# A change to a kernel

A Trainium2 kernel in raw Bass. Each change is traced through the code before it is run; then its result is given, and at the end why.

## The inputs

From the reference program:

~~~python
kernel_name = 'mk_gnn_resnorm_d4_gnn_r32_65c6c1'
~~~

The reference program's inputs, by name, type and shape:

~~~text
x: float32 [3125, 128]
src: int32 [53125]
dst: int32 [53125]
edge_attr_9: float32 [53125, 9]
edge_weight: float32 [53125]
L0_gnn_W_in: float32 [128, 128]
L0_gnn_b_in: float32 [128]
L0_gnn_Wq: float32 [128, 128]
L0_gnn_bq: float32 [128]
L0_gnn_Wk: float32 [128, 128]
L0_gnn_bk: float32 [128]
L0_gnn_Wv: float32 [128, 128]
L0_gnn_bv: float32 [128]
L2_gnn_W: float32 [128, 128]
L2_gnn_att_src: float32 [4, 32]
L2_gnn_att_dst: float32 [4, 32]
L2_gnn_bias: float32 [128]
L2_gnn_gamma: float32 [128]
L2_gnn_beta: float32 [128]
L3_gnn_w0: float32 [32, 1, 32]
L3_gnn_w1: float32 [32, 1, 32]
L3_gnn_w2: float32 [32, 1, 32]
L3_gnn_w3: float32 [32, 1, 32]
L3_gnn_w4: float32 [32, 1, 32]
~~~

## The kernel

This version passes the check below. Parts that the changes do not touch are left out, as marked.

~~~python
import numpy as np
import concourse.bass as bass
from concourse import mybir
from contextlib import ExitStack
F32 = mybir.dt.float32
I32 = mybir.dt.int32
BF16 = mybir.dt.bfloat16
ALU = mybir.AluOpType
ACT = mybir.ActivationFunctionType
AX = mybir.AxisListType.X
P = 128
N = 3125
E = 53125
D = 128
G = 4
GE = G * P
NG = 2 * -(-E // (2 * GE))
EP = NG * GE
TN = -(-N // P)
NC = TN * P
TW = TN + 1
NP = TW * P
TX = 28
assert TX >= TW and TX % 8 == 4
PAD_DST = NC - 1
MASK = 1.0e30
# ... lines 27 to 33 stand in the diff
    def __init__(self, nc, name):
        self.nc, self.name, self.stack, self.sems = nc, name, ExitStack(), []
    def __enter__(self):
        return self
    def __exit__(self, *error):
        closed = self.stack.__exit__(*error)
        if self.sems:
            self.nc.clear_and_free_semaphores(self.sems)
            self.nc.all_engine_barrier()
        return closed
    def sb(self, name, shape, dtype=F32):
        return self.stack.enter_context(self.nc.sbuf_tensor(f"{self.name}_{name}", shape, dtype))
# ... lines 46 to 51 left out
    def sem(self, name):
        self.sems.append(self.nc.alloc_semaphore(name=f"{self.name}_{name}"))
        return self.sems[-1]
    def block(self):
        return self.stack.enter_context(self.nc.Block())
def bc(ap, axis, n):
    shape = list(ap.shape)
    return ap.unsqueeze(axis).to_broadcast(shape[:axis] + [n] + shape[axis:])
def prepare(nc, d, c, zeros, fill):
    with Stage(nc, "prep") as s:
# ... lines 62 to 64 left out
        brk = s.sb("brk", [P, EP // P])
        key = s.sb("key", [P, EP // P])
        w = s.sb("w", [P, NG * G])
        end = s.sb("end", [1, 1])
        iota_i = s.sb("iota_i", [P, P], I32)
        pid_i = s.sb("pid_i", [P, 1], I32)
        loaded, zeroed, made, iotas, ones, moved, brk_ready, key_ready, stored = (
            s.sem(n) for n in ("loaded", "zeroed", "made", "iotas", "ones", "moved", "brk_ready", "key_ready",
                               "stored"))
# ... lines 74 to 84 stand in the diff
            sp.dma_start(d.brk[EP:EP + 1].rearrange("(p r) -> p r", p=1), end[:]).then_inc(stored, 16)
            sp.wait_ge(brk_ready, 1)
            sp.dma_start(d.brk[0:EP].rearrange("(p c) -> p c", p=P), brk[:]).then_inc(stored, 16)
            sp.wait_ge(key_ready, 1)
            sp.dma_start(d.key.rearrange("(p c) -> p c", p=P), key[:]).then_inc(stored, 16)
            sp.wait_ge(loaded, 96)
            sp.wait_ge(stored, 16 * 4)
# ... lines 92 to 98 stand in the diff
            nc.gpsimd.memset(c.lower[:], 1.0).then_inc(ones, 1)
            nc.gpsimd.iota(iota_i[:], pattern=[[1, P]], base=0, channel_multiplier=0).then_inc(iotas, 1)
            nc.gpsimd.iota(pid_i[:], pattern=[[0, 1]], base=0, channel_multiplier=1).then_inc(iotas, 1)
            pool.wait_ge(ones, 2)
            nc.gpsimd.affine_select(out=c.ident[:], in_=c.ident[:], compare_op=ALU.is_equal, fill=0.0,
                                    base=0, pattern=[[-1, P]], channel_multiplier=1).then_inc(made, 1)
            nc.gpsimd.affine_select(out=c.lower[:], in_=c.lower[:], compare_op=ALU.is_ge, fill=0.0,
                                    base=0, pattern=[[-1, P]], channel_multiplier=1).then_inc(made, 1)
            pool.wait_ge(made, 2)
        @block.vector
        def _(dve):
            nc.vector.memset(zeros[:], 0.0).then_inc(zeroed, 1)
            nc.vector.memset(end[:], -MASK).then_inc(zeroed, 1)
# ... lines 112 to 114 left out
            dve.wait_ge(loaded, 96)
            nc.vector.tensor_tensor(brk[:], prv[:], cur[:], ALU.subtract).then_inc(moved, 1)
            dve.wait_ge(moved, 3)
            nc.vector.tensor_scalar(c.trash[:], c.pid[:], float(TRASH), None, ALU.add).then_inc(moved, 1)
            nc.vector.tensor_scalar(brk[:], brk[:], MASK, None, ALU.mult).then_inc(brk_ready, 1)
            nc.vector.scalar_tensor_tensor(key[:], cur[:], float(NC), src[:], ALU.mult,
                                           ALU.add).then_inc(key_ready, 1)
# ... lines 122 to 127 left out
def node_tables(nc, c, s, loads, fix, w_row, stores, hidden=None, b_row=None, beside=None):
# ... lines 129 to 132 left out
    ht = [s.sb(f"ht{b}", [P, Q, P]) for b in two]
    rows = [s.sb(f"rows{b}", [P, Q, width]) for b in two]
# ... lines 135 to 137 left out
    loaded, cleared, weights, chained, staged, transposed, xt_ready, hid, ht_ready, multiplied, rows_ready = (
        s.sem(n) for n in ("loaded", "cleared", "weights", "chained", "staged", "transposed", "xt_ready", "hid",
                           "ht_ready", "multiplied", "rows_ready"))
    stored = [s.sem(f"stored{b}") for b in two]
    block = s.block()
    pairs = TX // Q // 2
    def quads(engine, quad):
        with engine.Fori(0, pairs) as i:
            for b in two:
                quad(i * 2 + b, i, b)
        quad(2 * pairs, pairs, 0)
    @block.sync
    def _(sp):
        sp.wait_ge(cleared, 1)
        for tile, source in loads:
            sp.dma_start(tile, source).then_inc(loaded, 16)
        if beside:
            beside(sp, "first")
        def store(q, i, b):
            sp.wait_ge(rows_ready, q * Q + 2 * Q)
            for table, a, z in stores:
                sp.dma_start(table[bass.ds(q * (Q * P), Q * P), :].rearrange("(t p) f -> p t f", p=P),
                             rows[b][:, :, a:z]).then_inc(stored[b], 16)
            if beside:
                beside(sp, "rows", q)
        quads(sp, store)
        for b in two:
            sp.wait_ge(stored[b], 16 * len(stores) * (pairs + 2 - b))
        if beside:
            beside(sp, "last")
    @block.vector
    def _(dve):
        count = [0]
        def chain(instruction):
            count[0] += 1
            instruction.then_inc(chained, 1)
            dve.wait_ge(chained, count[0])
        def stage(q, b):
            nc.vector.tensor_copy(xs[b][:], c.x[:, bass.ds(q * Q, Q), :]).then_inc(staged, 1)
        def out(q, i, b):
            dve.wait_ge(stored[b], (i + 1) * (16 * len(stores)))
            for t in tiles:
                dve.wait_ge(multiplied, q * Q + (t + 1))
                if b_row is None:
                    nc.vector.tensor_copy(rows[b][:, t, :], p_rows[t][:]).then_inc(rows_ready, 1)
                else:
                    nc.vector.tensor_tensor(rows[b][:, t, :], p_rows[t][:], b_row[:],
                                            ALU.add).then_inc(rows_ready, 1)
        def quad(q, i, b):
            if not isinstance(q, int):
# ... lines 188 to 192 left out
        dve.wait_ge(loaded, 16 * len(loads))
# ... lines 194 to 199 left out
        quads(dve, quad)
    @block.scalar
    def _(act):
        def quad(q, i, b):
            act.wait_ge(transposed, q + 2)
            nc.scalar.copy(xt[b][:], p_xt[b][:]).then_inc(xt_ready, 1)
            if hidden:
                act.wait_ge(hid, q + 1)
                nc.scalar.activation(ht[b][:], p_ht[b][:], ACT.Identity, bias=hidden[1][:]).then_inc(ht_ready, 1)
        act.wait_ge(weights, 1)
        quads(act, quad)
    @block.tensor
    def _(pe):
# ... lines 213 to 217 left out
        def quad(q, i, b):
            if not isinstance(q, int):
# ... lines 220 to 223 left out
                pe.wait_ge(ht_ready, q + 1)
            for t in tiles:
                pe.wait_ge(rows_ready, q * Q + (t + 1))
                nc.tensor.matmul(p_rows[t][:], (ht if hidden else xt)[b][:, t, :], w_row[:], start=True,
                                 stop=True).then_inc(multiplied, 1)
        pe.wait_ge(weights, 1)
        pe.sem_inc(transposed, 1)
        transpose(0, 0)
        quads(pe, quad)
# ... lines 233 to 239 stand in the diff
        w_qkv = s.sb("w_qkv", [P, 3 * D])
        b_qkv = s.sb("b_qkv", [P, 3 * D])
        loads = [(w_in[:], d.W_in), (b_in[:], d.b_in.rearrange("(p o) -> p o", o=1))]
        for n, (w, b) in enumerate(((d.Wq, d.bq), (d.Wk, d.bk), (d.Wv, d.bv))):
            loads += [(w_qkv[:, n * D:(n + 1) * D], w), (b_qkv[:, n * D:(n + 1) * D], bc(b, 0, P))]
        def finish(chain):
# ... lines 246 to 259 stand in the diff
    H, HD = 4, 32
    with Stage(nc, "gatw") as s:
        w = s.sb("w", [P, D])
        b0 = s.sb("b0", [P, 1])
        heads = s.sb("heads", [P, D + 2 * H])
        loads = [(w[:], d.W2)]
        for n, att in enumerate((d.att_src, d.att_dst)):
            for h in range(H):
                col = D + n * H + h
# ... lines 269 to 273 left out
        node_tables(nc, c, s, loads, Fix(clear, lambda chain: None), heads,
                    [(d.xw_rows, 0, D + H), (d.dst_rows, D + H, D + 2 * H)], (w, b0))
U = 32
TPW = D + 7 * U
def tensor_tables(nc, d, c):
# ... lines 279 to 281 left out
    with Stage(nc, "tpw") as s:
# ... lines 283 to 286 left out
        for i in range(3):
            comp = slice(U + i, P, 3)
            loads += [(v2[comp, i, :], d.w[2]), (sV[comp, 0, i, :], d.w[3]), (sV[comp, 1, i, :], d.w[4])]
        def clear(chain):
            chain(nc.vector.memset(w[:], 0.0))
            chain(nc.vector.memset(v2[:], 0.0))
        def finish(chain):
            chain(nc.vector.tensor_scalar(w[:, 0:U], w[:, 0:U], scale[0], None, ALU.mult))
            chain(nc.vector.tensor_scalar(w[:, U:D].rearrange("p (w i) -> p i w", i=3), v2[:], scale[2], None,
                                          ALU.mult))
            chain(nc.vector.tensor_scalar(sU, sU, scale[1], None, ALU.mult))
            for n in range(2):
                chain(nc.vector.tensor_scalar(sV[:, n], sV[:, n], scale[3 + n], None, ALU.mult))
# ... lines 300 to 306 stand in the diff
    with engine.Fori(first, last) as turn:
        for place in range(RING):
            slot(turn, place)
    for g in range(last * RING, NG + behind):
        slot(g // RING, g % RING)
def later(turn, place, k):
    return turn + (place + k) // RING, (place + k) % RING
def read_bases(engine, c, registers, g):
    engine.reg_load(registers, c.bases[0:1, bass.ds(g * G, G)])
# ... lines 316 to 322 stand in the diff
    with Stage(nc, name) as s:
        ring = range(RING)
        cols = [s.sb(f"cols{b}", [P, 4 * G], I32) for b in ring]
        dst_row = [s.sb(f"dst_row{b}", [P, GE], I32) for b in ring]
        brk_row = [s.sb(f"brk_row{b}", [H, GE + 1]) for b in ring]
        win = [s.sb(f"win{b}", [P, G, WD]) for b in ring]
        gat = [s.sb(f"gat{b}", [P, G, TD]) for b in ring]
        off = [s.sb(f"off{b}", [P, 2, G]) for b in ring]
        away = s.sb("away", [P, 2, GE])
        pick = [s.sb(f"pick{b}", [P, G, P]) for b in ring]
        pick_t = [s.sb(f"pick_t{b}", [P, G, P]) for b in ring]
        prod = s.sb("prod", [P, G, D])
        score = [s.sb(f"score{b}", [P, G, H]) for b in ring]
        run = s.sb("run", [H, GE])
        top = [s.sb(f"top{b}", [H, GE]) for b in ring]
        step_up = s.sb("step_up", [H, 1])
        decay = s.sb("decay", [H, 1])
        decay_f = [s.sb(f"decay_f{b}", [P, 1]) for b in range(2)]
        less = s.sb("less", [P, G, H])
        prob = [s.sb(f"prob{b}", [P, G, D]) for b in range(2)]
        count = [s.sb(f"count{b}", [P, 2, G]) for b in ring]
        goes_on = [s.sb(f"goes_on{b}", [P, G]) for b in ring]
        msg = [s.sb(f"msg{b}", [P, G, D]) for b in range(2)]
        spread = s.sb("spread", [H, P])
        p_exp = s.ps("p_exp", [P, G, WD])
        p_score = s.ps("p_score", [H, GE])
        p_small = s.ps("p_top", [P, G * H + 1])
        p_top, p_decay = p_small[:, 0:G * H].rearrange("p (t h) -> p t h", t=G), p_small[:, G * H:]
        p_sum = [s.ps(f"p_sum{b}", [P, G, 2, P]) for b in range(2)]
        if scatter:
            key_row = [s.sb(f"key_row{b}", [P, GE]) for b in ring]
# ... lines 354 to 357 left out
            first = s.sb("first", [P, G])
            to_f = s.sb("to_f", [P, G])
            to = [s.sb(f"to{b}", [P, G], I32) for b in ring]
            add = [s.sb(f"add{b}", [P, G]) for b in ring]
            p_add = s.ps("p_add", [P, G, 3])
            keyed, same_ready, firsts, chosen, added, targets, sums, added_up = (s.sem(n) for n in (
                "keyed", "same_ready", "firsts", "chosen", "added", "targets", "sums", "added_up"))
        ready = [s.sem(f"ready{b}") for b in ring]
        gathered = [s.sem(f"gathered{b}") for b in ring]
        (passed, began, offsets, counted, awayed, picked, expanded, multiplied, scored, flipped, ran, topped,
         risen, decayed, decayed_f, lowered, exped, messages, summed, rescaled, done) = (s.sem(n) for n in (
             "passed", "began", "offsets", "counted", "awayed", "picked", "expanded", "multiplied", "scored",
             "flipped", "ran", "topped", "risen", "decayed", "decayed_f", "lowered", "exped",
             "messages", "summed", "rescaled", "done"))
        LOADS = (3 + G + (1 if scatter else 0)) * 16
        STARTS = 4 + (2 if scatter else 0)
        pattern = "p t (d h) -> p t d h" if dots else "p t (h d) -> p t h d"
        block = s.block()
        @block.sync
        def _(sp):
            def load(turn, b):
                if isinstance(turn, int) and turn == 0:
                    pass
                else:
                    sp.wait_ge(topped, turn * RING + (b - RING + 1))
                g = turn * RING + b
                sp.dma_start(cols[b][:], d.cols[bass.ds(g, 1), :, :]).then_inc(ready[b], 16)
                sp.dma_start(dst_row[b][:], bc(d.dst[bass.ds(g * GE + 1, GE)], 0, P)).then_inc(ready[b], 16)
                sp.dma_start(brk_row[b][:], bc(d.brk[bass.ds(g * GE, GE + 1)], 0, H)).then_inc(ready[b], 16)
                if scatter:
                    sp.dma_start(key_row[b][:], bc(d.key[bass.ds(g * GE, GE)], 0, P)).then_inc(ready[b], 16)
                for t, base in enumerate(read_bases(sp, c, base_regs, g)):
                    sp.dma_start(win[b][:, t, :], window[bass.ds(base, P), :]).then_inc(ready[b], 16)
# ... lines 391 to 397 stand in the diff
        def _(pool):
            def gather(turn, b):
                if not (isinstance(turn, int) and turn == 0):
                    pool.wait_ge(messages, turn * RING + (b - RING + 1))
                pool.wait_ge(ready[b], (turn + 1) * LOADS)
                pool.sem_inc(passed, 1)
                for t in range(G):
                    pool.indirect_dma_start(
                        gat[b][:, t, :], None, table,
                        bass.IndirectOffsetOnAxis(ap=cols[b][:, t:t + 1], axis=0)).then_inc(gathered[b], 16)
# ... lines 408 to 413 stand in the diff
                    for t in range(G):
                        pool.indirect_dma_start(
                            d.A.rearrange("(n o) -> n o", o=1),
                            bass.IndirectOffsetOnAxis(ap=to[b][:, t:t + 1], axis=0),
                            add[b][:, t:t + 1], None, compute_op=ALU.add).then_inc(added_up, 16)
                if inside(*later(turn, b, 2)):
                    gather(*later(turn, b, 2))
                if scatter and inside(turn, b):
                    pool.wait_ge(added_up, (turn * RING + (b + 1)) * (G * 16))
                    pool.sem_inc(passed, 1)
            nc.gpsimd.memset(acc[:, 1, :, :], 0.0).then_inc(began, 1)
            pipeline(pool, slot, 2)
        @block.scalar
        def _(act):
# ... lines 428 to 436 left out
            def one_hots_end(turn, b):
                g = turn * RING + b
                act.wait_ge(awayed, (g + 1) * (2 * G))
                if not (isinstance(turn, int) and turn == 0):
# ... lines 441 to 446 left out
                else:
                    for t in range(G):
                        last = nc.scalar.activation(pick[b][:, t, :], away[:, 1, t * P:(t + 1) * P], ACT.Relu,
                                                    scale=count[b][:, 1, t:t + 1], bias=count[b][:, 0, t:t + 1])
                    last.then_inc(picked, 1)
                act.wait_ge(picked, (g + 1) * 2)
            def probabilities(turn, b):
                act.wait_ge(lowered, turn * RING + (b + 1))
                nc.scalar.activation(
                    prob[b % 2][:].rearrange(pattern, h=H), bc(less[:], 2, HD) if dots else bc(less[:], 3, HD),
# ... lines 457 to 465 left out
        @block.vector
        def _(dve):
            def wait(counter, turn, b, n=1, steps=1):
                dve.wait_ge(counter, turn * (RING * steps) + (b * steps + n))
            def offset(turn, b):
# ... lines 471 to 475 left out
                nc.vector.tensor_scalar(off[b][:, 1, :], base, c.pid[:], -1.0, ALU.add,
                                        ALU.mult).then_inc(offsets, 1)
                if not dots:
                    wait(counted, turn, b)
                    nc.vector.tensor_scalar(count[b][:, 0, :], goes_on[b][:], -1.0, 2.0, ALU.mult,
                                            ALU.add).then_inc(offsets, 1)
                    nc.vector.tensor_scalar(count[b][:, 1, :], goes_on[b][:], 2.0, None,
                                            ALU.subtract).then_inc(offsets, 1)
            def pair_keys(turn, b):
                nc.vector.scalar_tensor_tensor(key[:], cols[b][:, G:2 * G], float(NC), cols[b][:, 0:G], ALU.mult,
                                               ALU.add).then_inc(keyed, 1)
            def repeated(turn, b):
                wait(keyed, turn, b)
                for t in range(G):
                    nc.vector.scalar_tensor_tensor(
                        same[t][:], key_row[b][:, 0:(t + 1) * P], key[:, t:t + 1], earlier[:, (G - 1 - t) * P:],
                        ALU.is_equal, ALU.mult, accum_out=repeats[:, t:t + 1]).then_inc(same_ready, 1)
            def target(turn, b):
                wait(same_ready, turn, b, G, G)
                nc.vector.tensor_scalar(first[:], repeats[:], 1.0, None, ALU.is_equal).then_inc(firsts, 1)
                nc.vector.tensor_scalar(to_f[:], key[:], c.trash[:], None, ALU.subtract).then_inc(firsts, 1)
            def target_or_trash(turn, b):
                wait(firsts, turn, b, 2, 2)
                nc.vector.tensor_tensor(to_f[:], to_f[:], first[:], ALU.mult).then_inc(chosen, 1)
            def target_out(turn, b):
                wait(chosen, turn, b)
                if not (isinstance(turn, int) and turn == 0):
                    dve.wait_ge(gathered[b], turn * (G * 16))
                nc.vector.tensor_scalar(to[b][:], to_f[:], c.trash[:], None, ALU.add).then_inc(targets, 1)
            def total_weight(turn, b):
                wait(added, turn, b)
                nc.vector.tensor_reduce(add[b][:], p_add[:], AX, ALU.add).then_inc(sums, 1)
            def product(turn, b):
                dve.wait_ge(gathered[b], (turn + 1) * (G * 16))
                wait(expanded, turn, b)
                if dots:
                    nc.vector.tensor_tensor(prod[:], p_exp[:], gat[b][:, :, 0:D], ALU.mult).then_inc(multiplied, 1)
                else:
                    nc.vector.tensor_tensor(prod[:, :, 0:H], p_exp[:], gat[b][:, :, D:D + H],
                                            ALU.add).then_inc(multiplied, 1)
            def scores(turn, b):
                wait(multiplied, turn, b)
                if dots:
                    nc.vector.tensor_reduce(score[b][:], prod[:].rearrange("p t (d h) -> p t h d", h=H), AX,
                                            ALU.add).then_inc(scored, 1)
                else:
                    nc.vector.scalar_tensor_tensor(score[b][:], prod[:, :, 0:H], 0.2, prod[:, :, 0:H], ALU.mult,
                                                   ALU.max).then_inc(scored, 1)
            def maximum_so_far(turn, b):
                wait(flipped, turn, b)
                nc.vector.tensor_tensor_scan(run[:], brk_row[b][:, 0:GE], p_score[:],
                                             top[(b - 1) % RING][:, GE - 1:GE], ALU.add,
                                             ALU.max).then_inc(ran, 1)
            def maximum(turn, b):
                wait(ran, turn, b)
                nc.vector.tensor_tensor_scan(top[b][:, ::-1], brk_row[b][:, GE:0:-1], run[:, ::-1], -MASK,
                                             ALU.add, ALU.max).then_inc(topped, 1)
# ... lines 533 to 541 left out
            def message(turn, b):
                wait(exped, turn, b)
                nc.vector.tensor_tensor(msg[b % 2][:], gat[b][:, :, V0:V0 + D], prob[b % 2][:], ALU.mult).then_inc(messages, 1)
# ... lines 545 to 547 left out
            def accumulate(turn, b):
# ... lines 549 to 551 left out
                if not (isinstance(g, int) and g == 0):
                    dve.wait_ge(done, g * (G + 1))
                at = [acc[:, copy, :, bass.ds(bases[0], 1)] for copy in range(2)]
                nc.vector.tensor_scalar(at[1], at[1], decay_f[b % 2][:], None, ALU.mult).then_inc(done, 1)
                nc.vector.scalar_tensor_tensor(at[0], at[0], decay_f[b % 2][:], p_sum[b % 2][:, 0, :, 0:1], ALU.mult,
                                               ALU.add)
                for t in range(G):
                    if t:
                        wait(done, turn, b, t, G + 1)
                    a = 0 if t else 1
                    at = acc[:, t % 2, :, bass.ds(bases[t] + a, P - a)]
                    nc.vector.tensor_tensor(at, at, p_sum[b % 2][:, t, :, a:], ALU.add).then_inc(done, 1)
            if scatter:
                order = [(1, product), (0, lower), (0, decay_out), (1, scores), (3, offset), (1, total_weight),
                         (2, pair_keys), (0, message), (1, maximum_so_far), (2, repeated), (2, target), (1, maximum),
                         (2, target_or_trash), (-1, find_bases), (-1, accumulate), (1, rise), (2, target_out)]
            else:
                order = [(1, product), (1, scores), (0, lower), (0, decay_out), (3, offset), (-1, find_bases),
                         (0, message), (1, maximum_so_far), (1, maximum), (1, rise), (-1, accumulate)]
            def slot(turn, b):
                for k, stage in order:
# ... lines 573 to 575 left out
            heads = c.ident[0:H, 0:H]
            if dots:
                view, like = spread[:].rearrange("h (d k) -> h d k", k=H), bc(heads, 1, HD)
            else:
                view, like = spread[:].rearrange("h (k d) -> h k d", k=H), bc(heads, 2, HD)
            nc.vector.tensor_copy(view, like).then_inc(began, 1)
            nc.vector.memset(top[RING - 1][:], -MASK).then_inc(began, 1)
            nc.vector.memset(acc[:, 0, :, :], 0.0).then_inc(began, 1)
            if scatter:
# ... lines 585 to 588 left out
        @block.tensor
        def _(pe):
# ... lines 591 to 605 left out
            def flip(turn, b):
# ... lines 607 to 609 left out
                last.then_inc(flipped, 1)
            def maxima(turn, b):
                pe.wait_ge(topped, turn * RING + (b + 1))
                for t in range(G):
                    nc.tensor.matmul(p_top[:, t, :], top[b][:, t * P:(t + 1) * P], c.ident[0:H, 0:H],
# ... lines 615 to 617 left out
            def sum_up(turn, b):
                pe.wait_ge(messages, turn * RING + (b + 1))
                if not (isinstance(turn, int) and turn * RING + b < 2):
                    pe.wait_ge(done, turn * (RING * (G + 1)) + (b - 1) * (G + 1))
# ... lines 622 to 626 left out
            def slot(turn, b):
                for k, stage in ((1, flip), (2, expand), (0, sum_up), (1, maxima),
                                 (2, add_weights if scatter else None)):
# ... lines 630 to 633 left out
def finish_layer(nc, d, c, name, copies=2, divide=None, inner=None, out=None):
    with Stage(nc, name) as s:
        y = s.sb("y", [P, TN, D])
        square = s.sb("square", [P, D])
        sums = s.sb("sums", [P, TN])
        less_mean = s.sb("less_mean", [P, TN])
        var = s.sb("var", [P, TN])
        std = s.sb("std", [P, TN])
        x_beta = s.sb("x_beta", [P, TN, D])
        rows = s.sb("rows", [P, 3, D])
        p_y = [s.ps(f"p_y{k}", [P, 4, P]) for k in range(4)]
        p_den = [s.ps(f"p_den{k}", [P, 4, P]) for k in range(4)]
        loaded, chained, flipped, taken, meaned, squared, asked, rooted, shifted, ended, stored = (
            s.sem(n) for n in ("loaded", "chained", "flipped", "taken", "meaned", "squared", "asked", "rooted",
                               "shifted", "ended", "stored"))
        block = s.block()
        quads = [(k, min(k + 4, TN)) for k in range(0, TN, 4)]
        x = c.x[:, 0:TN, :]
        norms = 2 if inner else 1
        @block.sync
        def _(sp):
            if inner:
                for k in range(3):
                    sp.dma_start(rows[:, k, :], bc(inner[k], 0, P)).then_inc(loaded, 16)
            if out is not None:
                sp.wait_ge(ended, TN)
                whole = N // P
                sp.dma_start(out[0:whole * P, :].rearrange("(t p) f -> p t f", p=P),
                             c.x[:, 0:whole, :]).then_inc(stored, 16)
                sp.dma_start(out[whole * P:N, :], c.x[0:N - whole * P, whole, :]).then_inc(stored, 16)
                sp.wait_ge(stored, 32)
        @block.gpsimd
        def _(pool):
            if inner:
                pool.wait_ge(loaded, 48)
                nc.gpsimd.tensor_tensor(x_beta[:], x, bc(rows[:, 2, :], 1, TN), ALU.add).then_inc(shifted, 1)
        @block.tensor
        def _(pe):
            for q, (a, z) in enumerate(quads):
                if q >= 4:
                    pe.wait_ge(taken, q - 3)
                for which, banks in enumerate((p_y, p_den) if divide else (p_y,)):
                    for t in range(a, z):
                        for k in range(copies):
                            last = nc.tensor.matmul(banks[q % 4][:, t - a, :], c.acc[:, k, which, t * P:(t + 1) * P],
                                                    c.ident[:], start=k == 0, stop=k == copies - 1)
                last.then_inc(flipped, 1)
        @block.scalar
        def _(act):
            for n in range(norms):
                for q, (a, z) in enumerate(quads):
                    act.wait_ge(meaned, n * len(quads) + q + 1)
                    for t in range(a, z):
                        if n or t:
                            act.wait_ge(squared, n * TN + t)
# ... lines 689 to 692 left out
        @block.vector
        def _(dve):
            count = [0]
            def chain(*instructions):
                for instruction in instructions:
                    count[0] += 1
                    instruction.then_inc(chained, 1)
                dve.wait_ge(chained, count[0])
            def mean(a, z):
                nc.vector.tensor_scalar(less_mean[:, a:z], sums[:, a:z], -1.0 / D, None, ALU.mult).then_inc(meaned, 1)
            def deviation(n):
                dve.wait_ge(squared, (n + 1) * TN)
                nc.vector.tensor_scalar(var[:], var[:], 1.0 / D, EPS, ALU.mult, ALU.add).then_inc(asked, 1)
# ... lines 706 to 710 left out
            if inner:
                dve.wait_ge(loaded, 48)
            for q, (a, z) in enumerate(quads):
                dve.wait_ge(flipped, q + 1)
                bank, size = p_y[q % 4], z - a
                if divide:
                    every = p_den[q % 4][:, 0:size, :].rearrange(f"p t {pattern} -> p t h d", h=heads)[:, :, :, 0]
                    chain(nc.vector.tensor_scalar(den[:, 0:size, :], every, epsilon, 1.0e-30, ALU.add, ALU.max))
                    chain(nc.vector.reciprocal(den[:, 0:size, :], den[:, 0:size, :]))
                    order = "p t d h" if pattern == "(d h)" else "p t h d"
                    by_head = f"p t {pattern} -> {order}"
                    chain(nc.vector.tensor_tensor(
                        y[:, a:z, :].rearrange(by_head, h=heads), bank[:, 0:size, :].rearrange(by_head, h=heads),
                        bc(den[:, 0:size, :], 2 if pattern == "(d h)" else 3, D // heads), ALU.mult))
                made = y[:, a:z, :] if divide else bank[:, 0:size, :]
                chain(*[nc.vector.scalar_tensor_tensor(
                    y[:, t, :], made[:, t - a, :], 1.0, rows[:, 0, :] if inner else x[:, t, :], ALU.mult, ALU.add,
# ... lines 728 to 730 left out
            dve.wait_ge(meaned, len(quads))
            if inner:
                deviation(0)
                dve.wait_ge(shifted, 1)
                for a, z in quads:
                    chain(*[nc.vector.scalar_tensor_tensor(
                        y[:, t, :], y[:, t, :], less_mean[:, t:t + 1], rows[:, 1, :], ALU.add, ALU.mult)
                        for t in range(a, z)])
                    chain(*[nc.vector.scalar_tensor_tensor(
                        y[:, t, :], y[:, t, :], std[:, t:t + 1], x_beta[:, t, :], ALU.mult, ALU.add,
                        accum_out=sums[:, t:t + 1]) for t in range(a, z)])
                    mean(a, z)
                dve.wait_ge(meaned, 2 * len(quads))
            deviation(norms - 1)
            for t in range(TN):
                nc.vector.tensor_scalar(x[:, t, :], y[:, t, :], less_mean[:, t:t + 1], std[:, t:t + 1], ALU.add,
# ... lines 747 to 791 stand in the diff
        @block.tensor
        def _(pe):
            def flip_back(i, q):
                a, z = quads[q]
                pe.wait_ge(evacuated, (i + 1) * len(chunks) + (q + 1))
                if q:
                    pe.wait_ge(h_ready, (i + 1) * len(quads) + q)
                for t in range(a, z):
                    last = nc.tensor.transpose(p_t[:, t - a, :], ht[:, t * P:(t + 1) * P], c.ident[:])
                last.then_inc(flipped, 1)
            for a, z in quads:
                for t in range(a, z):
                    last = nc.tensor.transpose(p_h[:, t * P:(t + 1) * P], c.x[:, t, :], c.ident[:])
                last.then_inc(x_flipped, 1)
# ... lines 806 to 822 stand in the diff
                    else:
                        slot, turn = (k - KEEP) % SLOTS, (k - KEEP) // SLOTS
                        pe.wait_ge(landed[slot], (i * turns + (turn + 1)) * 16)
                        rows = ring[slot][:]
                    if k % 4 == 0:
                        pe.wait_ge(h_ready, i * len(quads) + (k // 4 + 1))
                    for n, (a, z) in enumerate(chunks):
# ... lines 830 to 843 stand in the diff
                    flip_back(i, q)
        @block.vector
        def _(dve):
            nc.vector.memset(ht[:, N:NC], 0.0)
            for q, (a, z) in enumerate(chunks):
                dve.wait_ge(x_flipped, q + 1)
                nc.vector.tensor_scalar(x01[:, a:z], p_h[:, a:z], ALPHA, None, ALU.mult).then_inc(x01_ready, 1)
            dve.sem_inc(evacuated, len(chunks))
# ... lines 852 to 867 stand in the diff
                    nc.scalar.copy(h[:, a:z, :], p_t[:, 0:z - a, :]).then_inc(h_ready, 1)
def tensor_edges(nc, d, c):
    a, b6, c6 = 10 ** -0.5, 30 ** -0.5, 2 * 30 ** -0.5
    with Stage(nc, "tp") as s:
        ring, two = range(RING), range(2)
        NT = NG * G
        attr = s.sb("attr", [P, NT, 9])
        mat = s.sb("mat", [P, NT, 3, 3])
        cols = [s.sb(f"cols{b}", [P, 4 * G], I32) for b in ring]
        gat = [s.sb(f"gat{b}", [P, G, TPW]) for b in ring]
        off = [s.sb(f"off{b}", [P, G]) for b in ring]
        away = s.sb("away", [P, GE])
        pick = [s.sb(f"pick{b}", [P, G, P]) for b in ring]
        msg = [s.sb(f"msg{b}", [P, G, 5, P]) for b in two]
        p_sum = [s.ps(f"p_sum{b}", [P, G, P]) for b in two]
        attr_in, passed, chained, offsets, awayed, picked, messages, summed, done = (
            s.sem(n) for n in ("attr_in", "passed", "chained", "offsets", "awayed", "picked", "messages", "summed",
                               "done"))
        ready = [s.sem(f"ready{b}") for b in ring]
        gathered = [s.sem(f"gathered{b}") for b in ring]
        block = s.block()
        @block.sync
        def _(sp):
            def load(turn, b):
                if not (isinstance(turn, int) and turn == 0):
                    sp.wait_ge(messages, turn * (RING * 6) + (b - RING + 1) * 6)
                sp.dma_start(cols[b][:], d.cols[bass.ds(turn * RING + b, 1), :, :]).then_inc(ready[b], 16)
            sp.dma_start(attr[:], d.attr).then_inc(attr_in, 16)
            pipeline(sp, load, 0)
        @block.gpsimd
        def _(pool):
            def slot(turn, b):
# ... lines 900 to 903 left out
                if not (isinstance(turn, int) and turn == 0):
# ... lines 905 to 911 left out
        @block.scalar
# ... lines 913 to 927 left out
        @block.vector
        def _(dve):
            count = [0]
            def chain(instruction):
                count[0] += 1
                instruction.then_inc(chained, 1)
                dve.wait_ge(chained, count[0])
# ... lines 935 to 938 left out
            def message(turn, b):
# ... lines 940 to 944 left out
                nc.vector.tensor_tensor(o[:, :, 0, :], row[:, :, 0:D], bc(y[:, :, 0], 2, D),
                                        ALU.mult).then_inc(messages, 1)
                nc.vector.tensor_tensor(o[:, :, 1, U:].rearrange("p t (w k) -> p t w k", k=3),
                                        bc(row[:, :, D:D + U], 3, 3), bc(y[:, :, 1:4], 2, U),
                                        ALU.mult).then_inc(messages, 1)
                nc.vector.tensor_tensor(o[:, :, 1:4, 0:U],
                                        row[:, :, D + U:D + 4 * U].rearrange("p t (j w) -> p t j w", j=3),
                                        bc(y[:, :, 1:4], 3, U), ALU.mult).then_inc(messages, 1)
                for j in range(3):
                    v = row[:, :, D + (4 + j) * U:D + (5 + j) * U]
                    nc.vector.tensor_tensor(o[:, :, 2 + j, U:].rearrange("p t (w k) -> p t w k", k=3),
                                            bc(v, 3, 3), bc(m[:, :, j, :], 2, U),
                                            ALU.mult).then_inc(messages, 1)
            def accumulate(turn, b):
# ... lines 959 to 961 left out
                for t in range(G):
                    if t > 1:
                        dve.wait_ge(done, g * G + (t - 1))
                    elif t == 0 and not (isinstance(g, int) and g == 0):
                        dve.wait_ge(done, g * G)
                    at = c.acc[:, t % 2, 0, bass.ds(bases[t], P)]
                    nc.vector.tensor_tensor(at, at, p_sum[b % 2][:, t, :], ALU.add).then_inc(done, 1)
# ... lines 969 to 973 left out
            for copy in two:
                chain(nc.vector.memset(c.acc[:, copy, 0, :], 0.0))
# ... lines 976 to 979 left out
            for i, k, j, f in ((0, 1, 1, a), (1, 0, 1, a), (0, 2, 0, a), (2, 0, 0, a), (1, 2, 3, a), (2, 1, 3, a),
                               (1, 1, 2, c6), (0, 0, 2, -b6), (2, 2, 2, -b6)):
                chain(nc.vector.tensor_scalar(mat[:, :, i, k], y2[j], f, None, ALU.mult))
            for i, f in ((0, -a), (2, a)):
                chain(nc.vector.scalar_tensor_tensor(mat[:, :, i, i], y2[4], f, mat[:, :, i, i], ALU.mult, ALU.add))
            pipeline(dve, slot, 2, 1)
        @block.tensor
        def _(pe):
            def slot(turn, b):
# ... lines 989 to 991 left out
                if not (isinstance(g, int) and g < 2):
                    pe.wait_ge(done, turn * (RING * G) + (b - 1) * G)
# ... lines 994 to 1025 left out
def build(nc, args, out):
# ... lines 1027 to 1029 left out
    d.A = scratch("A", (NC * NC + P,))
    d.brk = scratch("brk", (EP + 1,))
    d.key = scratch("key", (EP,))
    d.q_rows = scratch("q_rows", (TX * P, D))
    d.kv_rows = scratch("kv_rows", (TX * P, 2 * D))
    d.xw_rows = scratch("xw_rows", (TX * P, D + 4))
    d.dst_rows = scratch("dst_rows", (TX * P, 4))
    d.tp_rows = scratch("tp_rows", (TX * P, TPW))
    with Stage(nc, "all") as s:
        c.x = s.sb("x", [P, TX, D])
        c.acc = s.sb("acc", [P, 2, 2, NP])
        c.bases = s.sb("bases", [1, NG * G], I32)
        c.ident = s.sb("ident", [P, P])
        c.lower = s.sb("lower", [P, P])
        c.iota = s.sb("iota", [P, P])
# ... lines 1045 to 1062 stand in the diff
        gat_tables(nc, d, c)
        softmax_edges(nc, d, c, "gat", 4, d.dst_rows, d.xw_rows, 0, False)
        finish_layer(nc, d, c, "fin2", divide=(1e-16, 4, "(h d)"), inner=(d.bias, d.gamma, d.beta))
        tensor_tables(nc, d, c)
        tensor_edges(nc, d, c)
        finish_layer(nc, d, c, "fin3", out=out)
def lay_out(inputs):
    a = {k: np.asarray(v) for k, v in inputs.items()}
    pad = EP - E
    src = np.concatenate([a["src"].astype(np.int32), np.arange(pad, dtype=np.int32)])
    dst = np.concatenate([a["dst"].astype(np.int32), np.full(pad, PAD_DST, np.int32)])
    w = np.concatenate([a["edge_weight"], np.zeros(pad, np.float32)])
    attr = np.concatenate([a["edge_attr_9"], np.zeros((pad, 9), np.float32)])
    x = np.concatenate([a["x"], np.zeros((TX * P - N, D), np.float32)])
    def by_group(v):
        return v.reshape(NG, G, P).transpose(0, 2, 1)
    bases = dst[::P]
    after = np.concatenate([dst[1:], np.full(1, NC, np.int32)])
    cols = np.concatenate([by_group(src), by_group(dst), by_group(np.repeat(bases, P)), by_group(after)], axis=2)
    arrays = {
        "x": x, "src": src, "dst": np.concatenate([np.full(1, -1, np.int32), dst, np.full(1, NC, np.int32)]),
        "bases": bases.reshape(1, -1), "cols": cols, "wcol": w.reshape(NG * G, P).T,
        "attr": attr.reshape(NG * G, P, 9).transpose(1, 0, 2),
# ... lines 1086 to 1092 left out
def kernel(**inputs):
# ... lines 1094 to 1099 left out
    out = nc.dram_tensor("out", (N, D), F32, kind="ExternalOutput").ap()
# ... lines 1101 to 1103 left out
~~~

## The check

Each version is built for the chip and then run in the instruction-level simulator with its race detector on. The run must end, and the outputs must be finite and agree with the reference within bounds. A version can fail by a data race, a semaphore race, a deadlock, NaN or inf, wrong values, a read of memory that it has not written, or a refusal by the build. The simulator fills memory that was never written with NaN and refuses most reads of bytes that still belong to an earlier tile. The race detector takes semaphore waits and drains, with what follows from them, as order. Queue order serves between TensorE's matmuls and transposes, except in the row-tile case below; on another engine it does not order a compute instruction's write after an earlier compute instruction's read, whatever the distance. It also counts as data races, when nothing orders them, two engines on one PSUM bank and 32-partition quadrant, reads included; two matmuls from different row tiles of one tiling mode into one bank and quadrant; and two Pool instructions in which different Q7 cores both read or both write the same 16 partitions, the cores being counted from each operand's start partition. A wait on an engine's compute instruction covers its earlier compute instructions. Most reads of SBUF or PSUM bytes last written under another tensor's name are refused, padding included.

## Change 1, to the kernel above

~~~diff
--- before.py
+++ after.py
@@ -27,7 +27,8 @@
 TRASH = NC * NC
 EPS = 1.0e-5
 RING = 4
-FIRST_FILLS, QUAD_FILLS = 4, 2
+PREP_FILLS, QUAD_FILLS = 3, 1
+FILLED = (PREP_FILLS, PREP_FILLS + QUAD_FILLS * (TX // 4), 15, 20, TN)
 STEPS = 10
 ALPHA = 0.1
 class Stage:
@@ -74,11 +75,11 @@
         block = s.block()
         @block.sync
         def _(sp):
+            sp.dma_start(c.x[:], d.x.rearrange("(t p) f -> p t f", p=P)).then_inc(loaded, 16)
             sp.dma_start(cur[:], d.dst[1:EP + 1].rearrange("(p c) -> p c", p=P)).then_inc(loaded, 16)
             sp.dma_start(prv[:], d.dst[0:EP].rearrange("(p c) -> p c", p=P)).then_inc(loaded, 16)
             sp.dma_start(src[:], d.src.rearrange("(p c) -> p c", p=P)).then_inc(loaded, 16)
             sp.dma_start(c.bases[:], d.bases).then_inc(loaded, 16)
-            sp.dma_start(c.x[:], d.x.rearrange("(t p) f -> p t f", p=P)).then_inc(loaded, 16)
             sp.dma_start(w[:], d.wcol).then_inc(loaded, 16)
             sp.wait_ge(zeroed, 2)
             sp.dma_start(d.A[TRASH:TRASH + P].rearrange("(p r) -> p r", p=P), zeros[:, 0:1]).then_inc(stored, 16)
@@ -92,7 +93,8 @@
         @block.scalar
         def _(act):
             act.wait_ge(zeroed, 2)
-            fill(act, 0, FIRST_FILLS)
+            act.wait_ge(loaded, 96)
+            fill(act, 0, PREP_FILLS, 0)
         @block.gpsimd
         def _(pool):
             nc.gpsimd.memset(c.ident[:], 1.0).then_inc(ones, 1)
@@ -233,7 +235,7 @@
 class Fix:
     def __init__(self, clear, finish):
         self.clear, self.finish = clear, finish
-def attention_tables(nc, d, c, fill, filled):
+def attention_tables(nc, d, c, fill):
     with Stage(nc, "qkv") as s:
         w_in = s.sb("w_in", [P, D])
         b_in = s.sb("b_in", [P, 1])
@@ -246,14 +248,8 @@
             chain(nc.vector.tensor_scalar(w_qkv[:, 0:D], w_qkv[:, 0:D], 0.25, None, ALU.mult))
             chain(nc.vector.tensor_scalar(b_qkv[:, 0:D], b_qkv[:, 0:D], 0.25, None, ALU.mult))
         def beside(sp, when, quad=None):
-            if when == "first":
-                fill(sp, FIRST_FILLS, FIRST_FILLS)
-            elif when == "rows":
-                fill(sp, quad * QUAD_FILLS + 2 * FIRST_FILLS, QUAD_FILLS)
-            else:
-                done = 2 * FIRST_FILLS + QUAD_FILLS * (TX // 4)
-                fill(sp, done, TN - done)
-                sp.wait_ge(filled, 16 * TN)
+            if when == "rows":
+                fill(sp, quad * QUAD_FILLS + PREP_FILLS, QUAD_FILLS, 1)
         node_tables(nc, c, s, loads, Fix(lambda chain: None, finish), w_qkv,
                     [(d.q_rows, 0, D), (d.kv_rows, D, 3 * D)], (w_in, b_in), b_qkv, beside)
 def gat_tables(nc, d, c):
@@ -300,7 +296,7 @@
         node_tables(nc, c, s, loads, Fix(clear, finish), w, [(d.tp_rows, 0, TPW)])
 def pipeline(engine, slot, ahead, behind=0):
     assert behind <= RING
-    first = 1
+    first = 2
     last = (NG - ahead) // RING
     for g in range(-ahead, first * RING):
         slot(g // RING, g % RING)
@@ -316,7 +312,7 @@
     return [engine.snap(r, min_val=0, max_val=NC - 1) for r in registers]
 def inside(turn, place):
     return not isinstance(turn, int) or 0 <= turn * RING + place < NG
-def softmax_edges(nc, d, c, name, H, window, table, V0, scatter):
+def softmax_edges(nc, d, c, name, H, window, table, V0, scatter, fill=None, filled=None):
     dots = H == 8
     WD, TD, HD = window.shape[1], table.shape[1], D // H
     acc = c.acc
@@ -391,7 +387,16 @@
             base_regs = [sp.alloc_register(f"{name}_base{t}") for t in range(G)]
             for b in ring:
                 load(0, b)
-            with sp.Fori(1, NG // RING) as turn:
+            first = 1
+            if scatter:
+                for batch in range(2, len(FILLED)):
+                    fill(sp, FILLED[batch - 1], FILLED[batch] - FILLED[batch - 1], batch)
+                    if batch > 2:
+                        load(1, batch - 3)
+                for b in range(len(FILLED) - 3, RING):
+                    load(1, b)
+                first = 2
+            with sp.Fori(first, NG // RING) as turn:
                 for b in ring:
                     load(turn, b)
         @block.gpsimd
@@ -408,6 +413,11 @@
             def slot(turn, b):
                 if scatter and inside(turn, b):
                     g = turn * RING + b
+                    if isinstance(turn, int) and turn < 2:
+                        for batch, end in enumerate(FILLED):
+                            begin = FILLED[batch - 1] if batch else 0
+                            if begin < G * (g + 1):
+                                pool.wait_ge(filled[batch], 16 * (end - begin))
                     pool.wait_ge(targets, g + 1)
                     pool.wait_ge(sums, g + 1)
                     pool.sem_inc(passed, 1)
@@ -747,45 +757,34 @@
                                         ALU.mult).then_inc(ended, 1)
             dve.wait_ge(ended, TN)
 def propagate(nc, d, c):
-    SLOTS, KEEP = 3, 6
-    TAIL, HALF = TN - 1, P // 2
-    order = list(range(12)) + [TAIL] + list(range(12, TAIL))
+    SLOTS, KEEP = 3, 7
     CH = 512
     chunks = [(k, min(k + CH, N)) for k in range(0, N, CH)]
-    assert (TAIL - KEEP) % SLOTS == 0 and N - TAIL * P <= HALF
-    pairs, spare = len(chunks) // 2, TAIL * P
+    assert (TN - KEEP) % SLOTS == 0
     with Stage(nc, "prop") as s:
-        kept = [s.sb(f"kept{k}", [P, NC])[:] for k in range(KEEP)]
-        tail = c.acc[:, 1, 1, 0:pairs * CH + P]
+        kept = [s.sb(f"kept{k}", [P, NC])[:] for k in range(KEEP - 1)] + [c.acc[:, 1, 1, 0:NC]]
         ring = [s.sb(f"ring{k}", [P, NC]) for k in range(SLOTS)]
         h = c.acc[:, 1, 0, 0:NC].rearrange("p (t f) -> p t f", f=D)
         ht, x01 = c.acc[:, 0, 0, 0:NC], c.acc[:, 0, 1, 0:NC]
         p_h = s.ps("p_h", [P, len(chunks) * CH])
         p_t = s.ps("p_t", [P, 4, P])
-        x_flipped, x01_ready, h_ready, evacuated, block_done, flipped, tail_in, doubled = (
-            s.sem(n) for n in ("x_flipped", "x01_ready", "h_ready", "evacuated", "block_done", "flipped", "tail_in",
-                               "doubled"))
+        x_flipped, x01_ready, h_ready, evacuated, block_done, flipped = (
+            s.sem(n) for n in ("x_flipped", "x01_ready", "h_ready", "evacuated", "block_done", "flipped"))
         kept_in = [s.sem(f"kept_in{k}") for k in range(KEEP)]
         landed = [s.sem(f"landed{k}") for k in range(SLOTS)]
         used = [s.sem(f"used{k}") for k in range(SLOTS)]
         block = s.block()
-        turns = (TAIL - KEEP) // SLOTS
+        turns = (TN - KEEP) // SLOTS
         quads = [(k, min(k + 4, TN)) for k in range(0, TN, 4)]
         A = d.A[0:NC * NC].rearrange("(k p r) -> k p r", k=TN, p=P)
         @block.sync
         def _(sp):
-            sp.dma_start(h[HALF:P, TAIL, :], c.x[0:HALF, TAIL, :]).then_inc(doubled, 16)
             for k in range(KEEP):
                 sp.dma_start(kept[k], A[k]).then_inc(kept_in[k], 16)
-            by_pair = A[TAIL][0:HALF, 0:spare].rearrange("p (j o r) -> o p j r", o=2, r=CH)
-            for o in range(2):
-                sp.dma_start(tail[o * HALF:(o + 1) * HALF, 0:pairs * CH].rearrange("p (j r) -> p j r", r=CH),
-                             by_pair[o]).then_inc(tail_in, 16)
-            sp.dma_start(tail[0:HALF, pairs * CH:], A[TAIL][0:HALF, spare:]).then_inc(tail_in, 16)
             for k in range(SLOTS):
                 sp.sem_inc(used[k], 1)
             with sp.Fori(0, STEPS) as i:
-                for k in range(KEEP, TAIL):
+                for k in range(KEEP, TN):
                     slot, turn = (k - KEEP) % SLOTS, (k - KEEP) // SLOTS
                     sp.wait_ge(used[slot], i * turns + (turn + 1))
                     sp.dma_start(ring[slot][:], A[k]).then_inc(landed[slot], 16)
@@ -806,17 +805,7 @@
             pe.wait_ge(h_ready, len(quads))
             pe.wait_ge(x01_ready, len(quads))
             with pe.Fori(0, STEPS) as i:
-                for k in order:
-                    if k == TAIL:
-                        pe.wait_ge(tail_in, 48)
-                        pe.wait_ge(doubled, 16)
-                        pe.wait_ge(h_ready, i * len(quads) + len(quads))
-                        for n, (a, z) in enumerate(chunks):
-                            own = slice(n % 2 * HALF, (n % 2 + 1) * HALF)
-                            at = n // 2 * CH
-                            nc.tensor.matmul(p_h[:, a:z], h[own, TAIL, :], tail[own, at:at + z - a], start=False,
-                                             stop=False)
-                        continue
+                for k in range(TN):
                     if k < KEEP:
                         pe.wait_ge(kept_in[k], 16)
                         rows = kept[k]
@@ -830,14 +819,14 @@
                         if k == 0:
                             pe.wait_ge(evacuated, i * len(chunks) + (n + 1))
                         last = nc.tensor.matmul(p_h[:, a:z], h[:, k, :], rows[:, a:z], start=k == 0,
-                                                stop=k == TAIL - 1)
-                        if k == TAIL - 1:
+                                                stop=k == TN - 1)
+                        if k == TN - 1:
                             last.then_inc(block_done, 1)
                             if n >= 2:
                                 flip_back(i, n - 2)
-                    if KEEP <= k < TAIL - 1:
+                    if KEEP <= k < TN - 1:
                         last.then_inc(used[slot], 1)
-                    elif k == TAIL - 1:
+                    elif k == TN - 1:
                         pe.wait_ge(block_done, (i + 1) * len(chunks))
                         pe.sem_inc(used[slot], 1)
                 for q in range(len(quads) - 2, len(quads)):
@@ -852,16 +841,12 @@
             with dve.Fori(0, STEPS) as i:
                 for n, (a, z) in enumerate(chunks):
                     dve.wait_ge(block_done, i * len(chunks) + (n + 1))
-                    if n == len(chunks) - 1:
-                        nc.vector.scalar_tensor_tensor(ht[:, a + HALF:z + HALF], p_h[:, a:z], 1.0 - ALPHA, x01[:, a:z],
-                                                       ALU.mult, ALU.add)
                     nc.vector.scalar_tensor_tensor(ht[:, a:z], p_h[:, a:z], 1.0 - ALPHA, x01[:, a:z], ALU.mult,
                                                    ALU.add).then_inc(evacuated, 1)
         @block.scalar
         def _(act):
             for a, z in quads:
-                own = slice(0, HALF if a == TAIL else P)
-                nc.scalar.copy(h[own, a:z, :], c.x[own, a:z, :]).then_inc(h_ready, 1)
+                nc.scalar.copy(h[:, a:z, :], c.x[:, a:z, :]).then_inc(h_ready, 1)
             with act.Fori(0, STEPS) as i:
                 for q, (a, z) in enumerate(quads):
                     act.wait_ge(flipped, i * len(quads) + (q + 1))
@@ -1045,18 +1030,18 @@
         c.pid = s.sb("pid", [P, 1])
         c.w_parts = s.sb("w_parts", [P, NG * G, 3], BF16)
         c.trash = s.sb("trash", [P, 1])
-        def start():
+        def attention():
             with Stage(nc, "start") as first:
                 zeros = first.sb("zeros", [P, NC])
-                filled = first.sem("filled")
-                def fill(engine, block, count):
+                filled = [first.sem(f"filled{batch}") for batch in range(len(FILLED))]
+                def fill(engine, block, count, batch):
                     for k in range(count):
                         rows = d.A[bass.ds((block + k) * (P * NC), P * NC)].rearrange("(p r) -> p r", p=P)
-                        engine.dma_start(rows, zeros[:]).then_inc(filled, 16)
+                        engine.dma_start(rows, zeros[:]).then_inc(filled[batch], 16)
                 prepare(nc, d, c, zeros, fill)
-                attention_tables(nc, d, c, fill, filled)
-        start()
-        softmax_edges(nc, d, c, "attn", 8, d.q_rows, d.kv_rows, D, True)
+                attention_tables(nc, d, c, fill)
+                softmax_edges(nc, d, c, "attn", 8, d.q_rows, d.kv_rows, D, True, fill, filled)
+        attention()
         finish_layer(nc, d, c, "fin0", divide=(0.0, 8, "(d h)"))
         propagate(nc, d, c)
         finish_layer(nc, d, c, "fin1", copies=1)
~~~

### Trace

1. The hunks, in order.
 - Constants: `PREP_FILLS, QUAD_FILLS = 3, 1`. With `TX // 4` = 7, `FILLED` = (3, 10, 15, 20, 25).
 - `prepare`, sync: the load of `c.x` moves to the front.
 - `prepare`, scalar: a new wait `loaded` >= 96, then 3 fills on batch 0.
 - `attention_tables`: `beside` keeps only "rows"; the final `filled` wait goes.
 - `pipeline`: `first` goes from 1 to 2.
 - `softmax_edges`: SP issues batches 2 to 4 and `load(1, b)` unrolled; Pool waits on `filled[batch]`.
 - `propagate`: the half-height tail block goes; `KEEP` = 7, the seventh block in `c.acc[:, 1, 1, 0:NC]`.
 - `build`: `zeros` and five `filled` semaphores stay open through the softmax stage.

2. Constants: NG = 2 * 52 = 104, GE = 512, TN = 25, NC = 3200, RING = 4, chunks = 7, quads = 7.

3. `prepare`. Six loads of 16 give 96, so ACT's wait can be met, and none of those loads depends on ACT. `zeros` is written before `zeroed` reaches 2, which ACT awaits before reading it. Reordering the loads leaves the sum at 96, and all printed consumers wait for 96. Closed.

4. Do the fills cover A exactly once? ACT writes blocks 0 to 2. In attention `fill(sp, quad * QUAD_FILLS + PREP_FILLS, QUAD_FILLS, 1)` runs for q = 0 to 6 (`pairs` = 3, so 0..5, then 6): blocks 3 to 9. In softmax: `fill(sp, 10, 5, 2)`, `fill(sp, 15, 5, 3)`, `fill(sp, 20, 5, 4)`: blocks 10 to 24. That is 25 blocks, with semaphore totals 48, 112, 80, 80, 80. Pool waits `16 * (end - begin)`: the same figures. Each wait asks for the full total of its own semaphore, so no partial count can satisfy it. Each semaphore is fed from one queue.

5. Does Pool reach every wait? `pipeline(pool, slot, 2)` now unrolls g = -2..7, and `turn < 2` holds for g = 0..7. g = 0: limit 4, batches 0 and 1 (begin 0, 3). g = 2: limit 12 adds batch 2. g = 3: limit 16 adds batch 3. g = 4: limit 20, and 20 < 20 is false. g = 5: limit 24 adds batch 4. All five are met before the `Fori`, whose turns begin at 2. The tail turns (25 on) are ints but not below 2. So by g = 5 every fill has been observed, which also covers freeing `zeros` and clearing `filled` at the outer exit.

6. Can a group scatter into a block not yet filled? The target is `key`, dst * NC + src, so the block is dst // 128. The layout takes `bases = dst[::P]` and windows of 128 rows, hence dst is in order. If every node has an incoming edge, a tile of 128 edges spans at most 128 nodes, so tile t stays below row 128(t + 1) and group g below block 4(g + 1): precisely the limit. E = 17 * 3125, so on average group g reaches about row 30(g + 1); g = 4 is near row 150, block 1, against 20 filled blocks. The trash slots begin at NC * NC, beyond all fills, and are written in `prepare` under `stored`. Pad edges go to row 3199, in the last group, after batch 4. The real addresses are therefore ordered.

7. Does the indirect destination, written as all of `d.A`, overlap pending fills in the detector's eyes? Scatters at g = 0..4 run while batch 4 may be in flight on SP. Were the whole tensor counted, this would be a race. The code issues four accumulating DMAs per group with no wait between them, all naming the whole of `d.A`; that fits addresses taken from the indices. The Trainium skill does not say how a detector sees it. The bytes themselves are disjoint; a residual risk remains.

8. SP order and deadlock. SP issues loads 0..3, fills 10..19, `load(1, 0)` (waits `topped` >= 4 + 0 - 3 = 1), fills 20..24, `load(1, 1)` (>= 2), `load(1, 2)` (>= 3), `load(1, 3)` (>= 4), then `Fori(2, 26)`. Could Pool block what SP awaits? `topped` 1 needs the gather of group 0, issued at g = -2 with no filled wait. `topped` reaching 1 does not need Pool past g = 0, whose waits are batches 0 and 1, issued in earlier stages. Pool at g = 2 and g = 3 needs batches 2 and 3, both issued before the first `topped` wait. At g = 5 it needs batch 4, behind only `topped` >= 1. No cycle. The load conditions equal those that the loop would have used for turn 1; `LOADS` is unchanged. The non-scatter call keeps `first = 1`.

9. `first = 2` in the other pipelines: unrolled guards such as `isinstance(turn, int) and turn == 0` wait normally at turn 1, and `turn * RING + b < 2` is false there. DVE's (3, offset) gives a start of -3, with -3 // 4 = -1 and place 1, where `inside` rejects every stage but `offset`. The end, `last` = 25, is unaffected. More `snap` calls are traced; how the builder holds those registers is not visible.

10. Space in softmax. Persistent tensors come to about 73.4 KB (acc 53248, x 14336, w_parts 2496, bases 1664, constants). The softmax tensors come to about 99 KB, an allowance for lines 354 to 357 included. Adding zeros, 12800, gives about 186,000 bytes against about 212,800 usable. Fits. `propagate` had 6 + 3 buffers of 12800 and has again 6 + 3, plus the acc view. Closed.

11. `propagate`, buffers: `acc[:, 1, 1]` is kept[6], `acc[:, 1, 0]` is h, `acc[:, 0, 0]` is ht, `acc[:, 0, 1]` is x01. Disjoint. NC = 3200 fits NP = 3328. The prior readers of acc are in fin0, a closed stage.

12. Ring: (25 - 7) % 3 = 0, turns = 6. Slot 2 holds k = 9, 12, 15, 18, 21, 24. `used[2]` begins at 1, gains five by `last.then_inc` and one by `sem_inc` at k = 24 after `block_done` (i + 1) * 7. Next step's first wait is i * 6 + 1 with i = 1: 7 = 1 + 6. Matches. Slots 0 and 1 get six matmul increments each.

13. Block 24 is now contracted over 128 partitions. Are h rows 53..127 written and finite? ACT copies all partitions of `c.x`; the load, then fin0's writes `x[:, t, :]`, cover them. Later steps transpose `ht[:, 3072:3200]`, whose end `ht[:, N:NC]` the DVE sets to zero before its `evacuated` increments. A's rows there are zero fills, and the pad row adds weight 0. Zero times finite is zero. The removed duplicate (`a + HALF`) had only served the split tail.

14. Order with k = 24 last: `k % 4 == 0` at k = 24 waits i * 7 + 7, so quad 6 of the previous step is in. `flip_back` 0..4 run inside k = 24's chunk loop; ACT then overwrites h tiles 0..19, whose matmuls are earlier on PE and covered by `flipped`. Quad 6, which overwrites h[:, 24], follows the chunk loop. `start=k == 0` follows the `evacuated` wait, one chunk per bank. Each `p_h` chunk is read only after its last matmul's `block_done`. No row tiles remain. The printed hunks leave no use of `TAIL`, `HALF`, `doubled` or `tail_in`.

15. Weighing: no certain fault was found. The riskiest new access is a scatter into `d.A` while SP still fills later blocks; `if begin < G * (g + 1)` with the full-count wait closes it for the actual addresses. What remains is a detector that takes the whole tensor. The forecast is a pass.

Verdict before the run: it passes the check (chance of passing: 77 in 100).

### Result

The version passed the check. It also gave the right result on a Trainium2 chip.

## Why change 1 passed

A near version failed with a semaphore race:

~~~text
SemaphoreRace: Pool (I-1000) waits for semaphore $100 start_filled >= 64, which can be met by Activation (I-71) (incremented it to 16), Activation (I-72) (incremented it to 32), Activation (I-73) (incremented it to 48), SP (I-177) (incremented it to 64) and also by SP (I-203) (incremented it to 112), SP (I-177) (incremented it to 128), SP (I-203) (incremented it to 144), SP (I-209) (incremented it to 160): on hardware the wait may pass after either.
~~~

From that version to this one (the hunks that bear on the fault; one other is left out):

~~~diff
--- before.py
+++ after.py
@@ -28,5 +28,6 @@
 EPS = 1.0e-5
 RING = 4
-PREP_FILLS, QUAD_FILLS, GROUP_FILLS = 3, 1, 2
+PREP_FILLS, QUAD_FILLS = 3, 1
+FILLED = (PREP_FILLS, PREP_FILLS + QUAD_FILLS * (TX // 4), 15, 20, TN)
 STEPS = 10
 ALPHA = 0.1
@@ -94,5 +95,5 @@
             act.wait_ge(zeroed, 2)
             act.wait_ge(loaded, 96)
-            fill(act, 0, PREP_FILLS)
+            fill(act, 0, PREP_FILLS, 0)
         @block.gpsimd
         def _(pool):
@@ -249,5 +250,5 @@
         def beside(sp, when, quad=None):
             if when == "rows":
-                fill(sp, quad * QUAD_FILLS + PREP_FILLS, QUAD_FILLS)
+                fill(sp, quad * QUAD_FILLS + PREP_FILLS, QUAD_FILLS, 1)
         node_tables(nc, c, s, loads, Fix(lambda chain: None, finish), w_qkv,
                     [(d.q_rows, 0, D), (d.kv_rows, D, 3 * D)], (w_in, b_in), b_qkv, beside)
@@ -415,5 +415,8 @@
                     g = turn * RING + b
                     if isinstance(turn, int) and turn < 2:
-                        pool.wait_ge(filled, 16 * min(TN, G * (g + 1)))
+                        for batch, end in enumerate(FILLED):
+                            begin = FILLED[batch - 1] if batch else 0
+                            if begin < G * (g + 1):
+                                pool.wait_ge(filled[batch], 16 * (end - begin))
                     pool.wait_ge(targets, g + 1)
                     pool.wait_ge(sums, g + 1)
@@ -1031,9 +1034,9 @@
             with Stage(nc, "start") as first:
                 zeros = first.sb("zeros", [P, NC])
-                filled = first.sem("filled")
-                def fill(engine, block, count):
+                filled = [first.sem(f"filled{batch}") for batch in range(len(FILLED))]
+                def fill(engine, block, count, batch):
                     for k in range(count):
                         rows = d.A[bass.ds((block + k) * (P * NC), P * NC)].rearrange("(p r) -> p r", p=P)
-                        engine.dma_start(rows, zeros[:]).then_inc(filled, 16)
+                        engine.dma_start(rows, zeros[:]).then_inc(filled[batch], 16)
                 prepare(nc, d, c, zeros, fill)
                 attention_tables(nc, d, c, fill)
~~~

The weak point is Pool's accumulating scatter into `d.A` while SP still zeroes later blocks. `pool.wait_ge(filled[batch], 16 * (end - begin))` holds it. Each batch has its own semaphore, fed from one queue, and each wait asks for that batch's whole total: 48, 112, 80, 80 and 80. No other set of increments can meet it.

The near version counted all fills on one `filled` and waited for `16 * min(TN, G * (g + 1))`, which is 64 at g = 0. Its message shows that 64: three Activation increments (16, 32, 48) and one by SP I-177. The same total can also be reached with the increments listed at 112, 128, 144 and 160. Those SP instructions are likely the per-quad fills of `beside`, since 3 + 7 fills end at 160. The wait could then pass with an early block unzeroed and the scatter lose its additions.

The deciding rule comes from the message, and the Trainium skill's DMA page supports it: DMAs in flight on one semaphore can fill each other's count. Targets stay inside waited batches through `begin < G * (g + 1)`, given dst in order without large gaps.

The trace in hindsight. The forecast was right. Steps 4 and 5 decided it: totals of 48, 112, 80, 80 and 80, each awaited in full, with batch 4 first needed at g = 5. One figure is false: step 9's `last` = 25 does not hold for `pipeline(sp, load, 0)` in `tensor_edges`, where 104 // 4 is 26, though that end is unaffected too. Step 6 rested on an assumption about the inputs, that every node has an incoming edge; step 9 took the DVE's start of -3 from a pipeline call that is left out; step 10 used an allowance for lines 354 to 357. The result settles step 7's doubt: the detector raised no race between the scatters and the pending fills. It also settles the `snap` registers of step 9.

To carry over. When a consumer is let in after part of a series of DMAs, check that each wait names the full total of a semaphore which only the DMAs it needs increment, or that every other increment is ordered after the wait or after the increments it counts; a partial count on a shared semaphore can be met by later ones that are ordered after neither.
